# A change to a kernel

A Trainium2 kernel in raw Bass. Each change is traced through the code before it is run; then its result is given, and at the end why.

## The inputs

From the reference program:

~~~python
kernel_name = 'mk_recurrent_d4_jaxref_r8_a13bc9'
~~~

The reference program's inputs, by name, type and shape:

~~~text
L0_attn_x: float32 [4, 1024, 128]
L0_attn_fwd_in_proj_w: float32 [548, 128]
L0_attn_fwd_conv_w: float32 [288, 1, 4]
L0_attn_fwd_conv_b: float32 [288]
L0_attn_fwd_dt_bias: float32 [4]
L0_attn_fwd_A_log: float32 [4]
L0_attn_fwd_Dp: float32 [4]
L0_attn_fwd_norm_w: float32 [256]
L0_attn_fwd_out_proj_w: float32 [128, 256]
L0_attn_bwd_in_proj_w: float32 [548, 128]
L0_attn_bwd_conv_w: float32 [288, 1, 4]
L0_attn_bwd_conv_b: float32 [288]
L0_attn_bwd_dt_bias: float32 [4]
L0_attn_bwd_A_log: float32 [4]
L0_attn_bwd_Dp: float32 [4]
L0_attn_bwd_norm_w: float32 [256]
L0_attn_bwd_out_proj_w: float32 [128, 256]
L0_attn_layer_out_proj_w: float32 [128, 256]
L0_attn_layer_scale: float32 [128]
L0_ffn_w_fc: float32 [512, 128]
L0_ffn_b_fc: float32 [512]
L0_ffn_w_proj: float32 [128, 512]
L0_ffn_b_proj: float32 [128]
L1_attn_w_in: float32 [128, 384]
L1_attn_b_in: float32 [384]
L1_attn_w_out: float32 [128, 128]
L1_attn_b_out: float32 [128]
L1_ffn_W1: float32 [512, 128]
L1_ffn_b1: float32 [512]
L1_ffn_W2: float32 [128, 512]
L1_ffn_b2: float32 [128]
L1_ffn_scale: float32 []
L2_attn_Wqkv: float32 [128, 384]
L2_attn_bqkv: float32 [384]
L2_attn_Wproj: float32 [128, 128]
L2_attn_bproj: float32 [128]
L2_ffn_router_w: float32 [32, 128]
L2_ffn_router_bias: float32 [32]
L2_ffn_gate_w: float32 [32, 128, 128]
L2_ffn_up_w: float32 [32, 128, 128]
L2_ffn_down_w: float32 [32, 128, 128]
L2_ffn_sgate_w: float32 [512, 128]
L2_ffn_sup_w: float32 [512, 128]
L2_ffn_sdown_w: float32 [128, 512]
L3_attn_Wq: float32 [128, 128]
L3_attn_bq: float32 [128]
L3_attn_Wk: float32 [128, 128]
L3_attn_bk: float32 [128]
L3_attn_Wv: float32 [128, 128]
L3_attn_bv: float32 [128]
L3_attn_Wo: float32 [128, 128]
L3_attn_bo: float32 [128]
L3_ffn_W1: float32 [8, 128, 512]
L3_ffn_b1: float32 [8, 512]
L3_ffn_W2: float32 [8, 512, 128]
L3_ffn_b2: float32 [8, 128]
L3_ffn_Wr: float32 [128, 8]
L3_ffn_br: float32 [8]
~~~

## The kernel

This version passes the check below. Parts that the changes do not touch are left out, as marked.

~~~python
from contextlib import ExitStack, contextmanager
from dataclasses import dataclass
import math
import numpy as np
import concourse.bass as bass
from concourse import mybir
F32 = mybir.dt.float32
BF16 = mybir.dt.bfloat16
U32 = mybir.dt.uint32
I32 = mybir.dt.int32
ALU = mybir.AluOpType
ACT = mybir.ActivationFunctionType
X = mybir.AxisListType.X
P = 128
D = 128
BATCH, T = 4, 1024
NT = T // P
HALF = 512
# ... lines 19 to 21 left out
MH, MP, MS = 4, 64, 16
# ... lines 23 to 33 left out
NG = NH // GH
PARTS = 3
# ... lines 36 to 43 left out
E2, TOPK, SHARED = 32, 4, 4
E3 = 8
CH = HID // P
TILES2 = E2 + TOPK * BATCH * T // P
TILES3 = E3 + BATCH * T // P
TOK_TILES = BATCH * NT
ZERO_TILES = 8
# ... lines 51 to 57 left out
class Sequence:
    b: int
    x: object
    xn: object
    s_att: object
# ... lines 63 to 68 stand in the diff
    def cols(self, half):
        return self.xT[:, half * HALF:(half + 1) * HALF]
def build(nc, a, out):
    with ExitStack() as ctx:
# ... lines 73 to 81 stand in the diff
        s = sem_scope[0].enter_context(nc.semaphore(name))
        sems.append(s)
        return s
    @contextmanager
    def layer():
        sems.clear()
        with ExitStack() as scope:
            sem_scope[0] = scope
            yield
            with nc.Block() as block:
                @block.gpsimd
                def _(pool):
                    pool.dma_reset()
                    numbers = sorted(s.num for s in sems + pool_dma_sems)
                    starts = [k for k in numbers if k - 1 not in numbers]
                    ends = [k + 1 for k in numbers if k + 1 not in numbers]
                    for first, end in zip(starts, ends):
                        pool.sem_clear(range(first, end))
    def sb(c, name, shape, dt=F32):
        return c.enter_context(nc.sbuf_tensor(name, shape, dt))
    def ps(c, name, shape, dt=F32):
        return c.enter_context(nc.psum_tensor(name, shape, dt))
    def linker(eng, s):
        n = [0]
        def link(ins):
            n[0] += 1
            ins.then_inc(s, 1)
            eng.wait_ge(s, n[0])
        return link
    x_all = sb(ctx, "x", [P, BATCH, NT, D])
    ident = sb(ctx, "ident", [P, P])
    identb = sb(ctx, "identb", [P, P], BF16)
# ... lines 114 to 120 stand in the diff
    def weights(c, table, dt=F32):
        loads = []
        for name, shape in table:
            W[name] = sb(c, "w_" + name, shape, dt)
# ... lines 125 to 127 left out
    B, at = {}, 0
    bias_parts = sb(ctx, "bias_parts", [PARTS, BIAS_WIDTH], BF16)
    for name, width in BIASES:
        B[name] = bias_parts[:, at:at + width]
        at += width
    ones3 = sb(ctx, "ones3", [PARTS, P], BF16)
    ones_sq = sb(ctx, "ones_sq", [P, P], BF16)
    l3_base = sb(ctx, "l3_base", [P, D])
    negc_dram = nc.dram_tensor("negc_dram", [E3, D], F32, kind="Internal").ap()
# ... lines 137 to 144 stand in the diff
        link(dve.tensor_reduce(amax, v, X, ALU.max, apply_absolute_value=True))
        link(dve.tensor_scalar(amax, amax, 2.0 ** -126, None, ALU.max))
        link(dve.tensor_scalar(fill.bitcast(U32), amax.bitcast(U32), EXP_MASK, None, ALU.bitwise_and))
# ... lines 148 to 151 left out
    zero_filled = ctx.enter_context(nc.semaphore("zero_filled"))
    zero_stores = [(x2_rows, i) for i in range(0, TILES2, ZERO_TILES)] + [(x3_rows, i) for i in range(0, TILES3, ZERO_TILES)]
    def prepare(l0, load_list):
        ident8, dt_bias, wcomb, skip, neg_a, wfc_q, wpr_q = l0
        with ExitStack() as c:
# ... lines 157 to 172 left out
            rb1 = sb(c, "rb1", [P, E3, CH])
            ones8 = sb(c, "ones8", [E3, P])
            l3_b2 = sb(c, "p_l3_b2", [E3, D])
            l3_negc = sb(c, "l3_negc", [1, E3, D])
            brows = sb(c, "p_brows", [PARTS, BIAS_WIDTH])
            bsum = sb(c, "p_bsum", [PARTS, BIAS_WIDTH])
            bcut = sb(c, "p_bcut", [PARTS, 2, BIAS_WIDTH], BF16)
            psw = ps(c, "psw", [P, 2, 2, D])
            pst = ps(c, "pst", [P, 2, HID], BF16)
# ... lines 182 to 188 stand in the diff
                          (alog[:], a["alog"]), (dt_bias[:], a["dt_bias"])]
            n_loads = len(load_list) + len(once) + len(everywhere) + 1
            with nc.Block() as block:
                @block.sync
                def _(sp):
                    for dst, src in load_list + once:
                        sp.dma_start(dst[:], src).then_inc(loaded, 16)
# ... lines 196 to 205 stand in the diff
                        sp.dma_start(W["cw_xc"][MS:2 * MS, e, 2], taps_b[:, e], allow_slow_non_contiguous=True).then_inc(b_taps, 16)
                        sp.dma_start(W["cb_xc"][MS:2 * MS, e, 2:3], a["cb_b"][:, e:e + 1], allow_slow_non_contiguous=True).then_inc(b_taps, 16)
                    sp.wait_ge(b_taps, 64)
                    sp.wait_ge(ready, 2)
                    sp.dma_start(negc_dram.rearrange("(o e) d -> o e d", o=1), l3_negc[:]).then_inc(stored, 16)
                    sp.wait_ge(stored, 16)
                @block.gpsimd
                def _(pool):
                    pool.memset(zeros[:], 0.0)
                    pool.memset(ones_sq[:], 1.0)
                    pool.memset(ones3[:], 1.0)
                    pool.memset(ones_row[:], 1.0)
                    pool.memset(ones8[:], 1.0)
                    pool.memset(ones_col[:], 1.0)
                    pool.memset(eps_col[:], EPS).then_inc(filled, 1)
                @block.scalar
                def _(act):
                    act.wait_ge(loaded, 16 * n_loads)
                    act.activation(ea[:], alog[:], ACT.Exp).then_inc(exped, 1)
                    act.activation(rb1[:], b1[:], ACT.Relu).then_inc(exped, 1)
                @block.vector
                def _(dve):
                    link = linker(dve, dve_step)
# ... lines 229 to 234 stand in the diff
                    link(dve.tensor_tensor(brows[:], brows[:], bcut[:, 1], ALU.subtract))
                    link(dve.tensor_scalar(bsum[:], bcut[:, 0], ident[0:PARTS, 0:1], None, ALU.mult))
                    link(dve.scalar_tensor_tensor(bsum[:], bcut[:, 1], ident[0:PARTS, 1:2], bsum[:], ALU.mult, ALU.add))
                    link(dve.scalar_tensor_tensor(bias_parts[:], brows[:], ident[0:PARTS, 2:3], bsum[:], ALU.mult, ALU.add))
# ... lines 239 to 249 left out
                    dve.wait_ge(evac, 1)
# ... lines 251 to 277 left out
    def layer_norm(name, q, loads=()):
        x, xn, reverse = q.x, q.xn, q.xrT
        with ExitStack() as c:
# ... lines 281 to 284 left out
            step, centred, squared, sumsq, std, normed, turned, kept = (
                sem(name + n) for n in ("step", "centred", "squared", "sumsq", "std", "normed", "turned", "kept"))
            halves = [slice(0, NT // 2), slice(NT // 2, NT)]
# ... lines 288 to 293 left out
                    def _(sp):
                        for dst, src in loads:
                            sp.dma_start(dst[:], src).then_inc(loaded, 16)
                        sp.wait_ge(loaded, 16 * len(loads))
# ... lines 298 to 316 left out
                def _(act):
                    for i, ts in enumerate(halves):
                        act.wait_ge(centred, i + 1)
                        act.activation(sq[:, ts], xc[:, ts], ACT.Square).then_inc(squared, 1)
                    for i, ts in enumerate(halves):
                        act.wait_ge(sumsq, i + 1)
                        act.activation(sd[:, ts], ss[:, ts], ACT.Sqrt, scale=1.0 / D, bias=eps_col[:, 0:1]).then_inc(std, 1)
                    for i in range(2):
                        act.wait_ge(turned, i + 1)
                        act.copy(q.cols(i), psx[i][:]).then_inc(kept, 1)
                @block.tensor
                def _(pe):
                    for i, ts in enumerate(halves):
                        pe.wait_ge(normed, i + 1)
                        for t in range(NT)[ts]:
                            last = pe.transpose(psx[i][:, (t % (NT // 2)) * P:(t % (NT // 2) + 1) * P], xn[:, t], ident[:])
                        last.then_inc(turned, 1)
    def mamba_layer(seqs, l0):
        ident8, dt_bias, wcomb, skip, neg_a, wfc_q, wpr_q = l0
        n_ = "l0_"
        NU = 2 * BATCH
        NTILES = NU * NT
        HT = NT // 2
        R = 2 * MH
        NA = 2
# ... lines 342 to 403 left out
        order = [e for _, e in timed]
# ... lines 405 to 416 left out
        with ExitStack() as c:
# ... lines 418 to 444 left out
            gate = sb(c, n_ + "gate", [P, NT, D])
# ... lines 446 to 453 left out
            slots = [ps(c, f"{n_}job{i}", [P, 2, HALF]) for i in range(NA)]
# ... lines 455 to 458 left out
            halves = [slice(0, HT), slice(HT, NT)]
# ... lines 460 to 469 left out
            q_filled, q_tmp, q_done, hm_s, h_round, hq_s, s_gated, updated = (
# ... lines 471 to 493 left out
            with nc.Block() as block:
                @block.sync
                def _(sp):
                    for u in range(NU):
                        sp.wait_ge(silued, 3 * (u + 1))
                        if u >= 2:
                            sp.wait_ge(gs, NT * (u - 1))
                        sp.dma_start(bT[:, u % 2], cT[MS:2 * MS, u % 2]).then_inc(b_moved[u % 2], 16)
                @block.tensor
                def _(pe):
                    pe.wait_ge(zeroed, 5)
                    for e in order:
# ... lines 506 to 562 left out
                        elif kind == "ts_raw":
                            b = e[1]
                            pe.wait_ge(*freed_of("ln_turn", b))
                            for t in range(NT):
                                for d, src in ((0, xnT2), (1, xrT2)):
                                    first = t * R + d * MH
# ... lines 569 to 648 left out
                        elif kind == "fin":
                            _, m0, tiles = e
# ... lines 651 to 1005 left out
    def attention_layer(layer, seqs, loads, x_slots=None):
# ... lines 1007 to 1009 left out
        rows = max_rows + PARTS
# ... lines 1011 to 1017 left out
        STEPS = 24
# ... lines 1019 to 1028 left out
        ahead = max_events(0)
# ... lines 1030 to 1089 left out
        order, done, put = list(prelude), 0, 0
# ... lines 1091 to 1111 left out
        at = {}
# ... lines 1113 to 1129 left out
        with ExitStack() as c:
# ... lines 1131 to 1146 left out
                gate = sb(c, n + "gate", [P, NT, D])
                prod = sb(c, n + "prod", [P, NT // 2, D])
# ... lines 1149 to 1157 left out
                turned_f = sb(c, n + "turned", [P, 2, HALF])
# ... lines 1159 to 1176 left out
                summed = sem(n + "summed")
# ... lines 1178 to 1191 left out
            with nc.Block() as block:
# ... lines 1193 to 1302 left out
                def _(pe):
# ... lines 1304 to 1309 left out
                    for e in order:
                        kind = e[0]
                        if kind == "max":
# ... lines 1313 to 1319 left out
                            width = hi - lo
# ... lines 1321 to 1542 left out
                def _(dve):
# ... lines 1544 to 1547 left out
                    for e in order:
# ... lines 1549 to 1552 left out
                        if kind == "max":
                            _, G, qi, piece, h0, per = e
                            width = min((qi + 1) * P, (piece + 1) * HALF) - piece * HALF
# ... lines 1556 to 1621 left out
                        elif kind == "outer":
# ... lines 1623 to 1625 left out
                            to, base = (w2, "l1_w2") if which else (w1, "l1_w1")
# ... lines 1627 to 1636 left out
    def project_out(n, q, att, wo, bo, gate=None):
        x, s_att = q.x, q.s_att
        with ExitStack() as c:
# ... lines 1640 to 1642 left out
            prod = sb(c, n + "po_prod", [P, NT, D])
            turned, kept, done, stored, gated = (sem(n + "po_" + s) for s in ("turned", "kept", "done", "stored", "gated"))
            with nc.Block() as block:
                @block.tensor
                def _(pe):
                    for t in range(NT):
                        ins = pe.transpose(ps1[:, t * P:(t + 1) * P], att[:, t], ident[:])
                    ins.then_inc(turned, 1)
                    pe.wait_ge(kept, 1)
                    for t in range(NT):
                        pe.matmul(ps2[:, t], attT[:, t * P:(t + 1) * P], wo[:], start=True, stop=False)
                        ins = pe.matmul(ps2[:, t], ones3[:], bo, start=False, stop=True)
                    ins.then_inc(done, 1)
                @block.scalar
                def _(act):
                    act.wait_ge(turned, 1)
                    act.copy(attT[:], ps1[:]).then_inc(kept, 1)
                    if gate is None:
                        act.wait_ge(done, 1)
                        act.copy(s_att[:], ps2[:]).then_inc(stored, 1)
                if gate is not None:
                    @block.vector
                    def _(dve):
                        dve.wait_ge(done, 1)
                        dve.tensor_tensor(prod[:], ps2[:], gate[:], ALU.mult).then_inc(gated, 1)
                        dve.wait_ge(gated, 1)
                        dve.tensor_tensor(x[:], x[:], prod[:], ALU.add)
# ... lines 1670 to 1683 left out
    def route(n, xnT_all, router, rbias, rank, k_best, slots, experts, shares=None):
        n_e, n_tiles, N = rank.shape[-1], experts.shape[-1], TOK_TILES
        per = HALF // N
        with ExitStack() as c:
# ... lines 1688 to 1693 left out
            before = sb(c, n + "before", [P, n_e, N])
            count = sb(c, n + "count", [P, 4, n_e])
            slot_f = sb(c, n + "slot_f", [P, k_best, N])
            later = sb(c, n + "later", [1, n_tiles, n_e])
# ... lines 1698 to 1701 left out
            made, shifted, exped, step, picked, counted, masked = (
                sem(n + k) for k in ("made", "shifted", "exped", "rstep", "picked", "counted", "masked"))
            tiles, upto, first, one = (count[:, i] for i in range(4))
            with nc.Block() as block:
                @block.gpsimd
                def _(pool):
                    pool.memset(within[:, :, 1:], 1.0)
                    pool.memset(within[:, :, 0:1], 0.0).then_inc(masked, 1)
                @block.tensor
                def _(pe):
                    for t in range(N):
                        pe.matmul(psl[:, t], xnT_all[:, t // NT, t % NT * P:(t % NT + 1) * P], router[:], start=True, stop=False)
                        ins = pe.matmul(psl[:, t], ones3[:], rbias, start=False, stop=True)
                    ins.then_inc(made, 1)
                    pe.wait_ge(picked, 1)
                    for e in range(0, n_e, per):
                        es = slice(e, min(e + per, n_e))
                        flat = taken[:, es].rearrange("p e t -> p (e t)")
                        pe.matmul(psc[0][:, es].rearrange("p e t -> p (e t)"), W["earlier"][:], flat, start=True, stop=True)
                        ins = pe.matmul(psc[1][:, es].rearrange("p e t -> p (e t)"), ones_sq[:], flat, start=True, stop=True)
                    ins.then_inc(counted, 1)
                @block.scalar
                def _(act):
                    act.wait_ge(shifted, 1)
                    act.activation(pr[:], pr[:], ACT.Exp).then_inc(exped, 1)
                @block.vector
                def _(dve):
# ... lines 1729 to 1773 left out
                    link(dve.tensor_tensor(later[:], upto[0:1].unsqueeze(1).to_broadcast([1, n_tiles, n_e]),
                                           bcast(W["tile_ids"][:, 0:n_tiles], n_e), ALU.is_le))
                    link(dve.tensor_reduce(tile_e[:], later[:], X, ALU.add))
                    dve.tensor_scalar(experts[:], tile_e[:], n_e - 1.0, None, ALU.min)
    def place(pool, q, rows, slots):
# ... lines 1779 to 1802 stand in the diff
            h = sb(c, n + "h", [P, 4, P if gated else HID])
            pst = [ps(c, f"{n}pst{i}", [P, HALF]) for i in range(2)]
            psu = [ps(c, f"{n}psu{i}", [P, HALF]) for i in range(4)]
# ... lines 1806 to 1813 stand in the diff
                at = it * body + half * hb
                return view[:, at:at + hb] if isinstance(at, int) else view[:, bass.ds(at, hb)]
            with nc.Block() as block:
                @block.sync
                def _(sp):
                    def steps(it):
                        at = it * body
                        ids = experts[0:1, at:at + body] if isinstance(at, int) else experts[0:1, bass.ds(at, body)]
                        _, chosen = nc.values_load_multi_w_load_instructions(
                            ids, engines=[mybir.EngineType.SP], min_val=0, max_val=n_e - 1)
                        for k in range(body):
                            wait(sp, dn_made, it * body + k + 1 - body)
                            e = bass.ds(chosen[k], 1)
                            sp.dma_start(w[:, k], weights[e].rearrange("e p k -> p (e k)")).then_inc(w_loaded[k], 16)
                            if not gated:
                                sp.dma_start(negc[:, k], negc_dram[e]).then_inc(w_loaded[k], 16)
                    steps(0)
                    with sp.Fori(1, iters) as it:
                        steps(it)
                @block.gpsimd
# ... lines 1834 to 1845 stand in the diff
                        p2 = it * pairs + q
                        if 2 * q % hb == 0:
                            pe.wait_ge(x_loaded[2 * q // hb], 16 * (it + 1))
# ... lines 1849 to 1855 stand in the diff
                        if k % 2 == 0:
                            pe.wait_ge(x_kept, it * pairs + k // 2 + 1)
                        pe.wait_ge(w_loaded[k], (16 if gated else 32) * (it + 1))
                        wait(pe, h_ready, s - 3)
# ... lines 1860 to 1862 left out
                        ins.then_inc(up_made, 1)
                    def room(it, q):
                        wait(pe, y_out, it * pairs + q - 1)
                    def down(it, k):
                        s = it * body + k
                        wait(pe, h_ready, s + 1)
# ... lines 1869 to 1876 left out
                        ins.then_inc(dn_made, 1)
# ... lines 1878 to 1897 left out
                def _(act):
                    def load(it, half):
                        act.dma_start(xs[:, half], half_tiles(x_view, it, half)).then_inc(x_loaded[half], 16)
                    def keep(it, q, ahead):
                        p2 = it * pairs + q
# ... lines 1903 to 1909 stand in the diff
                        for k in range(body):
                            s = it * body + k
                            if k % 2 == 0 and k // 2 + 1 < pairs:
                                keep(it, k // 2 + 1, ahead)
                            wait(act, up_made, s + 1)
                            if gated:
                                wait(act, h_ready, s - 3)
                                act.activation(sg[:, k % 4], psu[k % 4][:, 0:P], ACT.Silu).then_inc(sg_ready, 1)
                            else:
                                wait(act, dn_made, s - 3)
                                for m in range(CH):
# ... lines 1921 to 1926 stand in the diff
                    with act.Fori(1, iters - 1) as it:
                        steps(it)
                    steps(iters - 1, ahead=False)
                @block.vector
# ... lines 1931 to 1942 stand in the diff
                        for k in range(body):
                            s = it * body + k
                            if gated:
# ... lines 1946 to 1951 stand in the diff
                        room(it, pairs - 1)
                    steps(0, None)
                    with dve.Fori(1, iters) as it:
                        steps(it, it - 1)
                    keep(iters - 1, pairs - 1)
    def between_layers(seqs2, seqs3, slots, shares, loads):
        n_ = "b_"
        NR, NB = 3, 5
        PER = NT // 4
# ... lines 1961 to 1984 left out
        order = [e for _, e in sorted(timed, key=lambda v: v[0])]
# ... lines 1986 to 1990 left out
        at, seen = {}, {}
# ... lines 1992 to 1994 left out
        with ExitStack() as c:
            back = sb(c, n_ + "back", [P, NB, TOPK, PER, D])
# ... lines 1997 to 1999 left out
            gate = sb(c, n_ + "gate", [P, NT, D])
            prod = sb(c, n_ + "prod", [P, PER, D])
# ... lines 2002 to 2008 left out
            den = sb(c, n_ + "den", [P, NT, NH])
            att = sb(c, n_ + "att", [P, NT, D])
# ... lines 2011 to 2016 stand in the diff
                                      "qk_sub", "exped", "kv_made", "kv_s", "ones_s"))
            ln_sum, ln_centre, ln_square, ln_var, ln_std, ln_norm = (
                sem(n_ + k) for k in ("ln_sum", "ln_centre", "ln_square", "ln_var", "ln_std", "ln_norm"))
            back_s = [sem(f"{n_}back{i}") for i in range(NB)]
# ... lines 2021 to 2035 left out
            with nc.Block() as block:
                @block.sync
                def _(sp):
                    for dst, src in loads:
                        sp.dma_start(dst[:], src).then_inc(loaded, 16)
                    sp.wait_ge(loaded, 16 * len(loads))
                @block.gpsimd
                def _(pool):
                    pool.memset(v[:, :, D:D + 1], 1.0).then_inc(ones_s, 1)
                    for e in order:
                        if e[0] == "gather":
                            _, b, q = e
                            k_at = at[e]
                            if k_at >= NB:
                                pool.wait_ge(summed, k_at - NB + 1)
                            for t in range(PER):
                                for k in range(TOPK):
                                    fetch(pool, back[:, k_at % NB, k, t], y2_rows, slots[:, k], b * NT + q * PER + t, back_s[k_at % NB])
# ... lines 2054 to 2122 left out
                def _(act):
                    for e in order:
# ... lines 2125 to 2127 left out
                        if kind == "sh":
# ... lines 2129 to 2131 left out
                            act.activation(sg[:, i % 2], slot_of(e)[:, 0], ACT.Silu).then_inc(sg_s, 1)
                        elif kind == "so":
                            if b >= 2:
                                act.wait_ge(gate_s, 4 * (b - 1))
                            act.copy(acc[:, b % 2].rearrange("p t d -> p (t d)"), flat(e)).then_inc(ring_a, 1)
                        elif kind == "gate":
                            act.wait_ge(summed, at[e] + 1)
                            if b:
                                act.wait_ge(prod_s, 4 * (b - 1) + e[2] + 1)
                            act.activation(gate[:, tiles_of(e[2])], acc[:, b % 2, tiles_of(e[2])], ACT.Silu).then_inc(gate_s, 1)
                        elif kind == "ln_square":
                            act.wait_ge(ln_centre, b + 1)
                            act.activation(sq[:], seqs3[b].xn, ACT.Square).then_inc(ln_square, 1)
                        elif kind == "ln_std":
                            act.wait_ge(ln_var, b + 1)
                            act.activation(sd, ss, ACT.Sqrt, scale=1.0 / D, bias=eps_col[:, 0:1]).then_inc(ln_std, 1)
                        elif kind == "ln_turn":
                            act.copy(seqs3[b].xT, flat(e)).then_inc(ring_a, 1)
# ... lines 2150 to 2163 left out
                            act.copy(attT[:], flat(e)).then_inc(ring_a, 1)
                        elif kind == "out_proj":
                            act.copy(seqs3[b].s_att.rearrange("p t d -> p (t d)"), flat(e)).then_inc(ring_a, 1)
# ... lines 2167 to 2172 stand in the diff
                            _, _, m, half = e
                            if b:
                                dve.wait_ge(*made("so", b - 1))
# ... lines 2176 to 2178 left out
                        elif kind == "comb":
# ... lines 2180 to 2182 left out
                            dve.wait_ge(back_s[i % NB], 16 * PER * TOPK * (i // NB + 1))
                            for k in range(TOPK):
# ... lines 2185 to 2190 left out
                                else:
                                    ins.then_inc(summed, 1)
                        elif kind == "upd":
                            ts = tiles_of(e[2])
                            dve.wait_ge(gate_s, at[e] + 1)
                            if at[e]:
                                dve.wait_ge(updated, at[e])
                            dve.tensor_tensor(prod[:], seqs2[b].s_att[:, ts], gate[:, ts], ALU.mult).then_inc(prod_s, 1)
                            dve.wait_ge(prod_s, at[e] + 1)
                            dve.tensor_tensor(seqs2[b].x[:, ts], seqs2[b].x[:, ts], prod[:], ALU.add).then_inc(updated, 1)
                        elif kind == "ln_sum":
                            dve.wait_ge(updated, 4 * (b + 1))
# ... lines 2203 to 2243 left out
    def linear_attention(q, beside):
        n, xT = f"a3{q.b}_", q.xT
        with ExitStack() as c0:
            att = sb(c0, n + "att", [P, NT, D])
            with ExitStack() as c:
# ... lines 2249 to 2258 left out
                made, freed, v_out, exped, kv_s, kvb_s, turned, kept, y_s, y_out, step, ones_s = (
                    sem(n + s) for s in ("made", "freed", "v_out", "exped", "kv_s", "kvb_s", "turned", "kept",
                                         "y_s", "y_out", "step", "ones_s"))
                with nc.Block() as block:
                    @block.gpsimd
                    def _(pool):
                        pool.memset(v[:, :, D:D + 1], 1.0).then_inc(ones_s, 1)
                        beside(pool)
                    @block.tensor
                    def _(pe):
# ... lines 2269 to 2284 left out
                        for p2 in range(NT // 2):
                            if p2 >= 2:
                                pe.wait_ge(y_out, p2 - 1)
# ... lines 2288 to 2292 left out
                    def _(dve):
# ... lines 2294 to 2302 left out
                        dve.tensor_scalar(kv[:, D:], W["head_ones"][:], pskv[:, D:D + 1], None, ALU.mult).then_inc(kvb_s, 1)
                        for p2 in range(NT // 2):
# ... lines 2305 to 2309 left out
                            dve.tensor_tensor(att[:, ts].rearrange("p t (h e) -> p t h e", e=DH),
                                              y[:, :, 0:D].rearrange("p t (h e) -> p t h e", e=DH), bcast(den[:, ts], DH), ALU.mult
                                              ).then_inc(y_out, 1)
                    @block.scalar
                    def _(act):
                        for t in range(NT):
                            act.wait_ge(freed, t + 1)
                            act.copy(v[:, t, 0:D], ring[t % 2][:, 2 * D:3 * D]).then_inc(v_out, 1)
                            act.activation(qk[:, t], qk[:, t], ACT.Exp).then_inc(exped, 1)
# ... lines 2319 to 2361 stand in the diff
                                     ("cw_xc", [P, 2, 3, TAPS]), ("cb_xc", [P, 2, 3]), ("block_mask", [P, INNER])])
        loads += weights(c, [("sel_head", [PARTS * SLOT, 2 * MH * P]), ("sel_group", [PARTS * SLOT, 2 * P])], BF16)
# ... lines 2364 to 2367 left out
        with layer():
            mamba_layer([Sequence(b, x_all[:, b], None, None, None) for b in every], l0)
        with nc.Block() as block:
            @block.sync
            def _(sp):
                sp.wait_ge(zero_filled, 16 * len(zero_stores))
    with ExitStack() as c:
        loads = weights(c, [("l1_wqkv", [P, 3 * D]), ("l1_bq", [P, 1]), ("l1_bk", [P, 1]), ("l1_wo", [P, D]),
                            ("l1_w1", [P, HID]), ("l1_b1", [P, CH]), ("l1_w2", [P, CH, D]), ("l1_scale", [1, 1])])
        xn, xnT = sb(c, "l1_xn", [P, 2, NT, D]), sb(c, "l1_xnT", [P, 2, T])
        with layer():
            attention_layer(1, [Sequence(b, x_all[:, b], xn[:, b % 2], None, xnT[:, b % 2]) for b in every], loads)
    with ExitStack() as c:
        first = weights(c, [("l2_router", [P, E2]), ("rank32", [P, E2]), ("tile_ids", [1, TILES2])])
        xn_all, xnT_all, s_first = sb(c, "l2_xn", [P, BATCH, NT, D]), sb(c, "l2_xnT", [P, BATCH, T]), sb(c, "l2_s", [P, NT, D])
        slots, shares = sb(c, "l2_slots", [P, TOPK, TOK_TILES], U32), sb(c, "l2_shares", [P, TOPK, TOK_TILES])
        experts = sb(c, "l2_experts", [1, TILES2], I32)
        seqs = [Sequence(b, x_all[:, b], xn_all[:, b], xn_all[:, b - 1] if b else s_first[:], xnT_all[:, b]) for b in every]
# ... lines 2386 to 2389 left out
        with ExitStack() as c2:
            loads = weights(c2, [("l2_wqkv", [P, 5 * D]), ("l2_bqk", [P, 4]), ("l2_wo", [P, D])])
            with layer():
                attention_layer(2, seqs, loads, slots)
        with layer():
# ... lines 2395 to 2403 stand in the diff
            route("r3_", xnT3, W["l3_router"], B["l3_rbias"], W["rank8"], 1, slots3, experts3)
# ... lines 2405 to 2414 stand in the diff
    sel_head = np.zeros((PARTS, SLOT, 2, MH, P), f4)
    sel_group = np.zeros((PARTS, SLOT, 2, MH, SLOT), f4)
    block = np.zeros((MH, SLOT, MH, MP), f4)
# ... lines 2418 to 2424 left out
    at = np.arange(P)
# ... lines 2426 to 2432 left out
    for _ in range(PARTS):
# ... lines 2434 to 2449 left out
def layouts(i):
# ... lines 2451 to 2496 left out
    gate = np.concatenate([i["L2_ffn_gate_w"].transpose(0, 2, 1), shared(i["L2_ffn_sgate_w"])])
    up = np.concatenate([i["L2_ffn_up_w"].transpose(0, 2, 1), shared(i["L2_ffn_sup_w"])])
    down = np.concatenate([i["L2_ffn_down_w"].transpose(0, 2, 1), i["L2_ffn_sdown_w"].T.reshape(SHARED, P, D)])
    experts = np.concatenate([gate, up, down], 2)
# ... lines 2501 to 2509 left out
    rows = {"b_fc": i["L0_ffn_b_fc"], "b_proj": i["L0_ffn_b_proj"],
# ... lines 2511 to 2527 left out
~~~

## The check

Each version is built for the chip and then run in the instruction-level simulator with its race detector on. The run must end, and the outputs must be finite and agree with the reference within bounds. A version can fail by a data race, a semaphore race, a deadlock, NaN or inf, wrong values, a read of memory that it has not written, or a refusal by the build. The simulator fills memory that was never written with NaN and refuses most reads of bytes that still belong to an earlier tile.

## Change 1, to the kernel above

~~~diff
--- before.py
+++ after.py
@@ -63,6 +63,7 @@
     xnT: object
     xrT: object = None
     pad: int = 0
+    rows: object = None
     @property
     def xT(self):
         return self.xnT[:, self.pad:self.pad + T]
@@ -73,9 +74,8 @@
         build_program(nc, a, out, ctx)
 def build_program(nc, a, out, ctx):
     placed = [ctx.enter_context(nc.semaphore(f"placed{b}")) for b in range(BATCH)]
-    fetched = [ctx.enter_context(nc.semaphore(f"fetched{k}")) for k in range(TOPK)]
     y_stored = [ctx.enter_context(nc.semaphore(f"y_stored{i}")) for i in range(2)]
-    pool_dma_sems = [*placed, *fetched, *y_stored]
+    pool_dma_sems = [*placed, *y_stored]
     sems = []
     sem_scope = [ctx]
     def sem(name):
@@ -114,7 +114,8 @@
     ones_row = sb(ctx, "ones_row", [1, P])
     ones_col = sb(ctx, "ones_col", [P, 1])
     eps_col = sb(ctx, "eps_col", [P, 1])
-    zeros = sb(ctx, "zeros", [P, D])
+    zeros = sb(ctx, "zeros", [P, D + 1])
+    partition = sb(ctx, "partition", [P, 1])
     def tile_cols(ap, t):
         return ap[:, t * P:(t + 1) * P]
     W = {}
@@ -137,8 +138,9 @@
     q_parts_dram = nc.dram_tensor("q_parts_dram", [2, PARTS, DH, NH, T], BF16, kind="Internal").ap()
     k_parts_dram = nc.dram_tensor("k_parts_dram", [2, PARTS, DH, NH, T], BF16, kind="Internal").ap()
     x2_rows, y2_rows, x3_rows, y3_rows = (
-        nc.dram_tensor(name, (tiles * P, D), F32, kind="Internal").ap()
-        for name, tiles in (("x2_rows", TILES2), ("y2_rows", TILES2), ("x3_rows", TILES3), ("y3_rows", TILES3)))
+        nc.dram_tensor(name, (tiles * P, width), F32, kind="Internal").ap()
+        for name, tiles, width in (("x2_rows", TILES2, D), ("y2_rows", TILES2, D), ("x3_rows", TILES3, D + 1),
+                                   ("y3_rows", TOK_TILES + 1, D)))
     m_parts_dram = nc.dram_tensor("m_parts_dram", [2, PARTS * GH * NT // 2, P], BF16, kind="Internal").ap()
     def quantise(dve, link, src, amax, fill, tmp, dst):
         v = src.rearrange("p (g k) -> p g k", k=QB)
@@ -182,7 +184,7 @@
             psc = ps(c, "psc", [1, E3 * D])
             psb = ps(c, "psb", [P, D])
             loaded, dve_step, filled, ready, exped = (sem("p_" + n) for n in ("loaded", "dve_step", "filled", "ready", "exped"))
-            evac, stored, b_taps = sem("p_evac"), sem("p_stored"), sem("p_b_taps")
+            evac, stored, b_taps, no_token = sem("p_evac"), sem("p_stored"), sem("p_b_taps"), sem("p_no_token")
             once = [(wb, a["wb"]), (brows, a["bias_rows"]), (opw, a["opw"]), (wl, a["wl"]), (normw, a["normw"]),
                     (wfc, a["wfc"]), (wpr, a["wpr"]), (ident, a["ident"]), (w2, a["l3_w2"]), (b1, a["l3_b1"]), (l3_b2, a["l3_b2"])]
             everywhere = [(lscale[:], a["lscale"]), (dp[:], a["dp"]),
@@ -196,10 +198,11 @@
                     sp.dma_start(x_all[:], a["x"].rearrange("b (t p) d -> p b t d", p=P)).then_inc(loaded, 16)
                     for dst, src in everywhere:
                         sp.dma_start(dst, src.partition_broadcast(P)).then_inc(loaded, 16)
-                    sp.wait_ge(filled, 1)
+                    sp.wait_ge(no_token, 1)
                     for rows, i in zero_stores:
+                        width = rows.shape[1]
                         sp.dma_start(rows.rearrange("(i p) d -> p i d", p=P)[:, i:i + ZERO_TILES],
-                                     zeros[:].unsqueeze(1).to_broadcast([P, ZERO_TILES, D])).then_inc(zero_filled, 16)
+                                     zeros[:, 0:width].unsqueeze(1).to_broadcast([P, ZERO_TILES, width])).then_inc(zero_filled, 16)
                     sp.wait_ge(loaded, 16 * n_loads)
                     taps_b = a["cw_b"].rearrange("(e k c) -> c e k", e=2, k=TAPS)
                     for e in range(2):
@@ -229,6 +232,9 @@
                     dve.wait_ge(loaded, 16 * n_loads)
                     dve.wait_ge(filled, 1)
                     dve.tensor_copy(identb[:], ident[:])
+                    link(dve.tensor_reduce(partition[:], W["earlier"][:], X, ALU.add))
+                    link(dve.tensor_scalar(partition[:], partition[:], -1.0, P - 1.0, ALU.mult, ALU.add))
+                    dve.tensor_scalar(zeros[:, D:D + 1], partition[:], float(BATCH * T), None, ALU.add).then_inc(no_token, 1)
                     link(dve.tensor_copy(bcut[:, 0], brows[:]))
                     link(dve.tensor_tensor(brows[:], brows[:], bcut[:, 0], ALU.subtract))
                     link(dve.tensor_copy(bcut[:, 1], brows[:]))
@@ -1779,24 +1785,26 @@
         for k in range(slots.shape[1]):
             for t in range(NT):
                 at = q.b * NT + t
-                pool.indirect_dma_start(rows, bass.IndirectOffsetOnAxis(slots[:, k, at:at + 1], 0), q.xn[:, t], None,
+                pool.indirect_dma_start(rows, bass.IndirectOffsetOnAxis(slots[:, k, at:at + 1], 0), q.rows[:, t], None,
                                         bounds_check=rows.shape[0] - 1).then_inc(placed[q.b], 16)
         pool.wait_ge(placed[q.b], 16 * slots.shape[1] * NT)
     def fetch(pool, dst, rows, slots, t, arrived):
         pool.indirect_dma_start(dst, None, rows, bass.IndirectOffsetOnAxis(slots[:, t:t + 1], 0),
                                 bounds_check=rows.shape[0] - 1).then_inc(arrived, 16)
-    def expert_tiles(n, gated, weights, n_e, body, experts, x_rows, y_rows):
+    def expert_tiles(n, gated, weights, n_e, body, experts, x_rows, y_rows, base=None):
         n_tiles = experts.shape[-1]
         iters, pairs, hb = n_tiles // body, body // 2, body // 2
         lag = 2
         width = weights.shape[-1]
+        stores = 16 if base is None else 16 * hb
         def wait(eng, s, value):
             if not isinstance(value, int) or value > 0:
                 eng.wait_ge(s, value)
         with ExitStack() as c:
             w = sb(c, n + "w", [P, body, width])
             negc = None if gated else sb(c, n + "negc", [1, body, D])
-            xs = sb(c, n + "xs", [P, 2, hb, D])
+            xs = sb(c, n + "xs", [P, 2, hb, x_rows.shape[1]])
+            ids = None if base is None else sb(c, n + "ids", [P, 2, hb], U32)
             y = sb(c, n + "y", [P, 2, hb, D])
             xsT = sb(c, n + "xsT", [P, 2, 2, P])
             sg = sb(c, n + "sg", [P, 4, P]) if gated else None
@@ -1806,8 +1814,8 @@
             psd = [ps(c, f"{n}psd{i}", [P, HALF]) for i in range(2)]
             w_loaded = [sem(f"{n}w_loaded{k}") for k in range(body)]
             x_loaded = [sem(f"{n}x_loaded{i}") for i in range(2)]
-            turned, x_kept, up_made, sg_ready, h_ready, dn_made, y_out = (
-                sem(n + k) for k in ("turned", "x_kept", "up_made", "sg_ready", "h_ready", "dn_made", "y_out"))
+            turned, x_kept, up_made, sg_ready, h_ready, dn_made, y_out, ids_kept = (
+                sem(n + k) for k in ("turned", "x_kept", "up_made", "sg_ready", "h_ready", "dn_made", "y_out", "ids_kept"))
             x_view = x_rows.rearrange("(i p) d -> p i d", p=P)
             y_view = y_rows.rearrange("(i p) d -> p i d", p=P)
             def half_tiles(view, it, half):
@@ -1834,12 +1842,23 @@
                 def _(pool):
                     def store(it, half):
                         pool.wait_ge(y_out, it * pairs + (half + 1) * hb // 2)
-                        pool.dma_start(half_tiles(y_view, it, half), y[:, half]).then_inc(y_stored[half], 16)
-                    with pool.Fori(0, iters) as it:
-                        for half in range(2):
-                            store(it, half)
+                        if base is None:
+                            pool.dma_start(half_tiles(y_view, it, half), y[:, half]).then_inc(y_stored[half], 16)
+                        else:
+                            for j in range(hb):
+                                pool.indirect_dma_start(y_rows, bass.IndirectOffsetOnAxis(ids[:, half, j:j + 1], 0), y[:, half, j], None,
+                                                        bounds_check=y_rows.shape[0] - 1).then_inc(y_stored[half], 16)
+                    if base is None:
+                        with pool.Fori(0, iters) as it:
+                            for half in range(2):
+                                store(it, half)
+                    else:
+                        for it in range(iters):
+                            for half in range(2):
+                                pool.wait_ge(ids_kept, 2 * it + half + 1)
+                                store(it, half)
                     for half in range(2):
-                        pool.wait_ge(y_stored[half], 16 * iters)
+                        pool.wait_ge(y_stored[half], stores * iters)
                 @block.tensor
                 def _(pe):
                     def turn(it, q):
@@ -1849,7 +1868,7 @@
                         wait(pe, x_kept, p2 - 1)
                         for k in range(2):
                             at = 2 * q + k
-                            ins = pe.transpose(pst[q % 2][:, k * P:(k + 1) * P], xs[:, at // hb, at % hb], ident[:])
+                            ins = pe.transpose(pst[q % 2][:, k * P:(k + 1) * P], xs[:, at // hb, at % hb, 0:D], ident[:])
                         ins.then_inc(turned, 1)
                     def up(it, k):
                         s = it * body + k
@@ -1903,7 +1922,7 @@
                         act.wait_ge(turned, p2 + 1)
                         wait(act, up_made, 2 * p2 - 2)
                         act.copy(xsT[:, q % 2], pst[q % 2][:, 0:2 * P].rearrange("p (k i) -> p k i", k=2)).then_inc(x_kept, 1)
-                        if ahead and 2 * (q + 1) % hb == 0:
+                        if ahead and base is None and 2 * (q + 1) % hb == 0:
                             load(it + 1, 2 * q // hb)
                     def steps(it, ahead=True):
                         keep(it, 0, ahead)
@@ -1921,6 +1940,9 @@
                                     ins = act.activation(h[:, k % 4, m * P:(m + 1) * P], psu[k % 4][:, m * P:(m + 1) * P], ACT.Relu,
                                                          bias=w[:, k, HID + m:HID + m + 1])
                                 ins.then_inc(h_ready, 1)
+                            if ahead and base is not None and k % hb == hb - 1:
+                                act.wait_ge(ids_kept, 2 * it + k // hb + 1)
+                                load(it + 1, k // hb)
                     for half in range(2):
                         load(0, half)
                     steps(0)
@@ -1931,12 +1953,21 @@
                 def _(dve):
                     def room(it, q):
                         if 2 * q % hb == 0:
-                            wait(dve, y_stored[2 * q // hb], it * 16)
+                            wait(dve, y_stored[2 * q // hb], it * stores)
+                    def keep_ids(it, half):
+                        wait(dve, y_stored[half], it * stores)
+                        dve.wait_ge(x_loaded[half], 16 * (it + 1))
+                        dve.tensor_copy(ids[:, half], xs[:, half, :, D]).then_inc(ids_kept, 1)
                     def keep(it, q):
                         half = 2 * q // hb
                         dve.wait_ge(dn_made, it * body + 2 * q + 2)
                         at = 2 * q % hb
-                        dve.tensor_copy(y[:, half, at:at + 2], psd[q % 2][:, 0:2 * D].rearrange("p (k d) -> p k d", k=2)).then_inc(y_out, 1)
+                        made_y = psd[q % 2][:, 0:2 * D].rearrange("p (k d) -> p k d", k=2)
+                        if base is None:
+                            dve.tensor_copy(y[:, half, at:at + 2], made_y).then_inc(y_out, 1)
+                        else:
+                            dve.tensor_tensor(y[:, half, at:at + 2], made_y, base[:].unsqueeze(1).to_broadcast([P, 2, D]), ALU.add
+                                              ).then_inc(y_out, 1)
                     def steps(it, before):
                         if before is not None:
                             keep(before, pairs - 1)
@@ -1946,6 +1977,8 @@
                                 wait(dve, sg_ready, s + 1)
                                 wait(dve, dn_made, s - 3)
                                 dve.tensor_tensor(h[:, k % 4], sg[:, k % 4], psu[k % 4][:, P:2 * P], ALU.mult).then_inc(h_ready, 1)
+                            if base is not None and k % hb == 1:
+                                keep_ids(it, k // hb)
                             if k >= lag and (k - lag) % 2 == 1:
                                 room(it, (k - lag) // 2)
                                 keep(it, (k - lag) // 2)
@@ -2011,6 +2044,7 @@
             attT = sb(c, n_ + "attT", [P, T])
             slots_ps = [ps(c, f"{n_}job{i}", [P, 2, HALF]) for i in range(NR)]
             pskv = ps(c, n_ + "pskv", [P, D + 1])
+            token = sb(c, n_ + "token", [P, 2, BATCH, NT])
             total, nmean, ss, sd, rstd = (ln[:, i] for i in range(5))
             (loaded, ring_made, ring_v, ring_a, sg_s, summed, gate_s, prod_s, updated, link_s, qk_sub, exped, kv_made, kv_s, ones_s) = (
                 sem(n_ + k) for k in ("loaded", "ring_made", "ring_v", "ring_a", "sg_s", "summed", "gate_s", "prod_s", "updated", "link",
@@ -2167,6 +2201,12 @@
                 @block.vector
                 def _(dve):
                     link = linker(dve, link_s)
+                    dve.memset(token[:, 0], 1.0)
+                    link(dve.memset(token[:, 1], float(P)))
+                    flat_token = token[:].rearrange("p k b t -> p k (b t)")
+                    link(dve.tensor_tensor_scan(flat_token[:, 1], flat_token[:, 0], flat_token[:, 1], -float(P), ALU.mult, ALU.add))
+                    for q in seqs3:
+                        dve.tensor_scalar(q.rows[:, :, D], token[:, 1, q.b], partition[:], None, ALU.add)
                     for e in order:
                         kind, b = e[0], e[1]
                         if kind == "sh":
@@ -2319,43 +2359,46 @@
                         act.wait_ge(turned, 1)
                         act.copy(qT[:], psq[:]).then_inc(kept, 1)
             project_out(n, q, att, W["l3_wo"], B["l3_bo"])
-    def top1_combine(q, slots, x_out):
-        n, x, s_att = f"e3{q.b}_", q.x, q.s_att
-        first = q.b * NT
-        slots = slots[:, :, first:first + NT]
+    def finish(seqs, y_rows, out):
+        n, halves = "f_", 2 * len(seqs)
+        HT = NT // 2
         with ExitStack() as c:
-            back = sb(c, n + "back", [P, NT, D])
-            gate = sb(c, n + "gate", [P, NT, D])
-            prod = sb(c, n + "prod", [P, NT, D])
-            summed, gate_s, step, updated, stored = (sem(n + k) for k in ("summed", "gate_s", "step", "updated", "stored"))
-            halves = [slice(0, NT // 2), slice(NT // 2, NT)]
+            y = sb(c, n + "y", [P, halves, HT, D])
+            gate = sb(c, n + "gate", [P, 2, HT, D])
+            prod = sb(c, n + "prod", [P, 2, HT, D])
+            warm = sb(c, n + "warm", [P, 1])
+            y_loaded = [sem(f"{n}y_loaded{i}") for i in range(halves)]
+            gate_s, prod_s, updated, stored, warm_s = (sem(n + k) for k in ("gate_s", "prod_s", "updated", "stored", "warm_s"))
+            def half_of(view, i):
+                return view[:, i % 2 * HT:(i % 2 + 1) * HT]
             with nc.Block() as block:
-                @block.gpsimd
-                def _(pool):
-                    for t in range(NT):
-                        fetch(pool, back[:, t], y3_rows, slots[:, 0], t, fetched[2 * t // NT])
+                @block.sync
+                def _(sp):
+                    for i in range(halves):
+                        sp.dma_start(y[:, i], y_rows[i * HT * P:(i + 1) * HT * P].rearrange("(t p) d -> p t d", p=P)).then_inc(y_loaded[i], 16)
+                    for i in range(halves):
+                        q = seqs[i // 2]
+                        sp.wait_ge(updated, i + 1)
+                        sp.dma_start(half_of(out[q.b].rearrange("(t p) d -> p t d", p=P), i), half_of(q.x, i)).then_inc(stored, 16)
+                    sp.wait_ge(stored, 16 * halves)
+                @block.scalar
+                def _(act):
+                    act.activation(warm[:], eps_col[:], ACT.Silu).then_inc(warm_s, 1)
+                    for i in range(halves):
+                        act.wait_ge(y_loaded[i], 16)
+                        if i >= 2:
+                            act.wait_ge(prod_s, i - 1)
+                        act.activation(gate[:, i % 2], y[:, i], ACT.Silu).then_inc(gate_s, 1)
                 @block.vector
                 def _(dve):
-                    link = linker(dve, step)
-                    for i, ts in enumerate(halves):
-                        dve.wait_ge(fetched[i], 8 * NT)
-                        dve.tensor_tensor(back[:, ts], back[:, ts], l3_base[:].unsqueeze(1).to_broadcast([P, NT // 2, D]), ALU.add
-                                          ).then_inc(summed, 1)
-                    for i, ts in enumerate(halves):
+                    for i in range(halves):
+                        q = seqs[i // 2]
                         dve.wait_ge(gate_s, i + 1)
-                        link(dve.tensor_tensor(prod[:, ts], s_att[:, ts], gate[:, ts], ALU.mult))
-                        dve.tensor_tensor(x[:, ts], x[:, ts], prod[:, ts], ALU.add).then_inc(updated, 1)
-                @block.scalar
-                def _(act):
-                    for i, ts in enumerate(halves):
-                        act.wait_ge(summed, i + 1)
-                        act.activation(gate[:, ts], back[:, ts], ACT.Silu).then_inc(gate_s, 1)
-                @block.sync
-                def _(sp):
-                    for i, ts in enumerate(halves):
-                        sp.wait_ge(updated, i + 1)
-                        sp.dma_start(x_out[:, ts], x[:, ts]).then_inc(stored, 16)
-                    sp.wait_ge(stored, 32)
+                        if i >= 2:
+                            dve.wait_ge(updated, i - 1)
+                        dve.tensor_tensor(prod[:, i % 2], half_of(q.s_att, i), gate[:, i % 2], ALU.mult).then_inc(prod_s, 1)
+                        dve.wait_ge(prod_s, i + 1)
+                        dve.tensor_tensor(half_of(q.x, i), half_of(q.x, i), prod[:, i % 2], ALU.add).then_inc(updated, 1)
     every = range(BATCH)
     with ExitStack() as c:
         loads = common + weights(c, [("wz", [P, 2, INNER]), ("wxc", [P, 2, 3 * P]), ("wdt", [P, 2, MH]),
@@ -2395,9 +2438,9 @@
             expert_tiles("t2_", True, a["l2_experts"], E2, 8, experts, x2_rows, y2_rows)
         loads = weights(c, [("l2_shared", [P, SHARED, 3 * D]), ("l3_wqkv", [P, 3 * D]), ("l3_wo", [P, D]), ("head_mask", [P, D]),
                             ("head_ones", [P, NH]), ("l3_router", [P, E3]), ("rank8", [P, E3])])
-        xn3, xnT3, s3 = (sb(c, "l3_xn", [P, BATCH, NT, D]), sb(c, "l3_xnT", [P, BATCH, T]), sb(c, "l3_s_att", [P, BATCH, NT, D]))
+        xn3, xnT3, s3 = (sb(c, "l3_xn", [P, BATCH, NT, D + 1]), sb(c, "l3_xnT", [P, BATCH, T]), sb(c, "l3_s_att", [P, BATCH, NT, D]))
         slots3, experts3 = sb(c, "l3_slots", [P, 1, TOK_TILES], U32), sb(c, "l3_experts", [1, TILES3], I32)
-        seqs3 = [Sequence(b, x_all[:, b], xn3[:, b], s3[:, b], xnT3[:, b]) for b in every]
+        seqs3 = [Sequence(b, x_all[:, b], xn3[:, b, :, 0:D], s3[:, b], xnT3[:, b], rows=xn3[:, b]) for b in every]
         with layer():
             between_layers(seqs, seqs3, slots, shares, loads)
         with layer():
@@ -2405,10 +2448,9 @@
         with layer():
             linear_attention(seqs3[-1], lambda pool: [place(pool, q, x3_rows, slots3) for q in seqs3])
         with layer():
-            expert_tiles("t3_", False, a["l3_experts"], E3, 4, experts3, x3_rows, y3_rows)
-        for q in seqs3:
-            with layer():
-                top1_combine(q, slots3, out[q.b].rearrange("(t p) d -> p t d", p=P))
+            expert_tiles("t3_", False, a["l3_experts"], E3, 8, experts3, x3_rows, y3_rows, l3_base)
+        with layer():
+            finish(seqs3, y3_rows, out)
 def constants():
     f4, bf = np.float32, mybir.dt.np(BF16)
     c = {"ident": np.eye(P, dtype=f4)}
~~~

### Trace

1. The hunks in order.
 - `Sequence` gains `rows`. `fetched` leaves `pool_dma_sems`.
 - `zeros` becomes [P, 129] and `partition` [P, 1] is new.
 - `x3_rows` is 129 wide. `y3_rows` becomes (TOK_TILES + 1) * P = 4224 rows in token order.
 - `prepare`: a new `no_token` semaphore, width-dependent zero stores, and three DVE instructions that make `partition` and `zeros[:, D]`.
 - `place` scatters `q.rows`.
 - `expert_tiles` gains `base`, `ids`, `ids_kept`, a scatter store, a later load and a base add.
 - `between_layers` gains `token`.
 - `top1_combine` becomes `finish`.
 - `xn3` is 129 wide, and t3 uses body 8.

2. Is `partition` really p? The passing matmul over `W["earlier"]` counts earlier tokens, so row p holds ones for columns after p and sums to 127 - p. Then -1 * (127 - p) + 127 = p. None of the later `weights` tables lists `earlier`, so it belongs to `common`, which heads the loads of `prepare`; the table itself is left out. DVE waits `loaded` first. Both writes of `partition` go through `link`, so each read follows a wait.

3. Who writes `zeros[:, D]`? Pool memsets all 129 columns, and DVE waits `filled` 1 before overwriting column 128 with 4096 + p. SP waits `no_token` 1, which follows both. x2 stores take `zeros[:, 0:128]`, x3 stores all 129. There are 20 + 5 stores, and the count comes from `len(zero_stores)`.

4. Token numbers: ones and 128s are scanned from -128, which gives 0, 128, ..., 3968. The first memset precedes the linked one on a FIFO engine, and the scan follows that wait. Adding `partition` gives b * 1024 + t * 128 + p in `q.rows[:, :, D]`. The layer norm writes columns 0:D, so nothing collides. `finish` reads `(t p)` over 512 rows per half, the same numbering.

5. Does every caller of `place` have `rows`? `seqs3` sets it. The layer-2 `seqs` does not. Whether `attention_layer` calls `place` stands in omitted lines, so that stays open.

6. t3 loops: 40 tiles, body 8, so iters 5, pairs 4, hb 4, stores 64. `keep_ids` runs at k = 1 (half 0) and k = 5 (half 1), so `ids_kept` is 2 * it + half + 1. ACT loads at k = 3 and k = 7, waiting for the same value. The turns of half 0 (q = 0, 1) were awaited by `keep` at k = 0, and those of half 1 (q = 2, 3) by k = 4. So `xs` is overwritten after both readers, on every trip with `ahead`.

7. Can the new waits circle? First trip: y_stored is skipped at 0, and x_loaded 16 comes from the opening loads. Middle trip, it = 2: `keep_ids(2, 0)` needs y_stored[0] 128, thus y_out 4 * 1 + 2 = 6, which DVE made at k = 5 of trip 1. `keep_ids(2, 1)` needs y_out 8, made by `keep(1, 3)` at the start of trip 2. Loads for trip 2 need ids_kept 3 and 4, both from trip 1. ACT at k = 7 needs dn_made s - 3, that is pairs 0 and 1 of the trip, whose PSUM room looks back two pairs. Last trip: `ahead=False`, and the final `keep(4, 3)` gives y_out 20, the value pool awaits. Pool ends at 64 * 5 = 320. The chain advances; the omitted PE order is the same function t2 already runs at body 8.

8. Are `ids` and `y` safe? Pool waits ids_kept and y_out before each scatter. DVE rewrites either only after y_stored[half] has the full it * 64, when all four scatters have landed. No wait takes an intermediate count, as the Trainium skill asks for DMA semaphores.

9. New operands: the base add has one PSUM input and one SBUF broadcast, output SBUF. The Trainium skill's page on PSUM allows VectorE one tensor input from PSUM. The id copy converts exact integers below 2^24. The largest id is 4096 + 127 = 4223, equal to the bounds check.

10. Do unordered scatters hit the same row? Token rows are unique. Padding rows of any tile write 4096 + p. The 40 tiles hold 4096 tokens, so 1024 rows are padding, and tiles past the last used one are wholly padding. Two such tiles in one half send writes to rows 4096 to 4223 with no wait between their DMAs. The Trainium skill's DMA page says that issuing on one queue does not order them. `finish` loads rows 0 to 4095 only, so these bytes reach no output. Within a single DMA the rows differ by partition. Whether the detector resolves rows of an indirect destination is not printed: scatters to `x3_rows` also run unordered, but on distinct rows, so they do not settle it.

11. `finish`: gate[i % 2] is rewritten after prod_s i - 1, and prod[i % 2] after updated i - 1, so for i = 2 both need the work of half 0. For i = 7 the values are 6. The in-place x add waits prod_s i + 1. Eight stores end at 128. `l3_base` was added once, before Silu, as in the removed code. All `fetched` uses shown went with the removed block.

12. Space: if HID is 512, w grows by about 16 KiB, and xs, y and negc by some 2 KiB each. The visible residents at t3 come to roughly 170 KiB of 208, with omitted tables not counted.

13. Weighing. Values, counts and waits agree on all printed lines. The riskiest new access is the scatter into `y_rows` by `ids`; its token rows are guarded by `pool.wait_ge(ids_kept, 2 * it + half + 1)` and by the `it * stores` waits. The dump rows are a real unordered double write to bytes nobody reads, and a detector that resolves indirect rows would report it as a data race; that is the first rival. An unseen layer-2 call of `place` is the second. The forecast is a narrow pass.

Verdict before the run: it passes the check (chance of passing: 57 in 100).

### Result

The version failed with a data race.

~~~text
RaceCondition: Single-core race (core 0)
WRITE(y3_rows) without proper synchronization with prior op WRITE(y3_rows) that updates y_stored1 to 16, but this WRITE only waited on y_stored1 >= 0 since its last clear or decrement (320 increments before that are not counted). Both are SDMA packets (numbered per (queue, engine) ring, over the whole run, in the order their producers registered them): prior is packet #332 on SWDGE queue 0 (qPoolDynamic) engine 10; current is packet #335 on SWDGE queue 0 (qPoolDynamic) engine 10: same ring (engine 10), but no packet from #332 up to (not including) #335 carries DMB or WB, and a bit on the later [cut]
Prior Instruction I-29384 :  PL DMACopy out=[dt.float32@y3_rows_set:[[128, 4224], [1, 128]]] in=[dt.float32@t3_y_set+512:[[1024, 128], [1, 128]], dt.uint32@t3_ids_set+4:[[8, 128], [1, 1]], R[Pool_val_4223_29382]] queue=qPoolDynamic mode=Copy oob_is_err=True cce_op=AluOpType.bypass single_packet=False ant_dge_precooked=False  update:S[y_stored1]+=16
Current Instruction I-29393 :  PL DMACopy out=[dt.float32@y3_rows_set:[[128, 4224], [1, 128]]] in=[dt.float32@t3_y_set+896:[[1024, 128], [1, 128]], dt.uint32@t3_ids_set+7:[[8, 128], [1, 1]], R[Pool_val_4223_29391]] queue=qPoolDynamic mode=Copy oob_is_err=True cce_op=AluOpType.bypass single_packet=False ant_dge_precooked=False  update:S[y_stored1]+=16
~~~

## Trying a fix

Step 10 found this fault. In y_stored1's message, `ids+4` and `ids+7` are slots j = 0 and 3 of half 1, first trip; the 320 uncounted increments are t2's. On engine 10, packet #335 rewrites what #332 wrote: the shared padding row `4096 + p`. Each in-flight slot needs its own dump rows.

~~~diff
--- before.py
+++ after.py
@@ -141,5 +141,5 @@
         nc.dram_tensor(name, (tiles * P, width), F32, kind="Internal").ap()
         for name, tiles, width in (("x2_rows", TILES2, D), ("y2_rows", TILES2, D), ("x3_rows", TILES3, D + 1),
-                                   ("y3_rows", TOK_TILES + 1, D)))
+                                   ("y3_rows", TOK_TILES + ZERO_TILES, D)))
     m_parts_dram = nc.dram_tensor("m_parts_dram", [2, PARTS * GH * NT // 2, P], BF16, kind="Internal").ap()
     def quantise(dve, link, src, amax, fill, tmp, dst):
@@ -235,5 +235,5 @@
                     link(dve.tensor_reduce(partition[:], W["earlier"][:], X, ALU.add))
                     link(dve.tensor_scalar(partition[:], partition[:], -1.0, P - 1.0, ALU.mult, ALU.add))
-                    dve.tensor_scalar(zeros[:, D:D + 1], partition[:], float(BATCH * T), None, ALU.add).then_inc(no_token, 1)
+                    dve.tensor_scalar(zeros[:, D:D + 1], partition[:], float(2 * BATCH * T), None, ALU.add).then_inc(no_token, 1)
                     link(dve.tensor_copy(bcut[:, 0], brows[:]))
                     link(dve.tensor_tensor(brows[:], brows[:], bcut[:, 0], ALU.subtract))
@@ -1806,4 +1806,5 @@
             xs = sb(c, n + "xs", [P, 2, hb, x_rows.shape[1]])
             ids = None if base is None else sb(c, n + "ids", [P, 2, hb], U32)
+            caps = None if base is None else sb(c, n + "caps", [P, 2, hb])
             y = sb(c, n + "y", [P, 2, hb, D])
             xsT = sb(c, n + "xsT", [P, 2, 2, P])
@@ -1815,4 +1816,5 @@
             w_loaded = [sem(f"{n}w_loaded{k}") for k in range(body)]
             x_loaded = [sem(f"{n}x_loaded{i}") for i in range(2)]
+            capped = sem(n + "capped")
             turned, x_kept, up_made, sg_ready, h_ready, dn_made, y_out, ids_kept = (
                 sem(n + k) for k in ("turned", "x_kept", "up_made", "sg_ready", "h_ready", "dn_made", "y_out", "ids_kept"))
@@ -1958,5 +1960,5 @@
                         wait(dve, y_stored[half], it * stores)
                         dve.wait_ge(x_loaded[half], 16 * (it + 1))
-                        dve.tensor_copy(ids[:, half], xs[:, half, :, D]).then_inc(ids_kept, 1)
+                        dve.tensor_tensor(ids[:, half], xs[:, half, :, D], caps[:, half], ALU.min).then_inc(ids_kept, 1)
                     def keep(it, q):
                         half = 2 * q // hb
@@ -1984,4 +1986,9 @@
                                 keep(it, (k - lag) // 2)
                         room(it, pairs - 1)
+                    if base is not None:
+                        for k in range(body):
+                            dve.tensor_scalar(caps[:, k // hb, k % hb:k % hb + 1], partition[:], float(BATCH * T + k * P), None, ALU.add
+                                              ).then_inc(capped, 1)
+                        dve.wait_ge(capped, body)
                     steps(0, None)
                     with dve.Fori(1, iters) as it:
~~~

Token ids stay below 4096, so `ALU.min` leaves them alone; padding, now 8192 + p, becomes 4096 + 128k + p for slot k. The largest is 5119, the new bound. The eight slots never share a row, and a slot's next trip waits for its half's full `it * stores`. Scatters stay in flight together. New are 32 bytes per partition and one semaphore. Later trips and `finish`, not reached by the failing run, may hide another fault. Chance of passing: 80 in 100.

The patched version passed the check.

The run confirms that, with eight dump blocks, all trips and `finish` pass; it was not run on a chip. This cures the fault: colliding writes get separate rows, with no added wait between scatters and no part of the change given up. `TOK_TILES + ZERO_TILES` is enough because `body` does not exceed `ZERO_TILES`. By the rule, completion waits between the scatters would also serve; that was not run.

## Why change 1 failed

The rule that decides the case: within one ring, a write after an earlier write is not ordered, so two DMAs in flight need disjoint rows or a completion wait. Step 10 names the page that gives it. Before the change, `half_tiles(y_view, it, half)` protected these lines: each tile, padding included, was stored to its own rows.

On a chip the double write is real, but these are plain copies and `finish` reads rows 0 to 4095 only. No output would be harmed (not run); only the checker objects.

The trace in hindsight. Step 10 found the fault, and its remark that the scatters to `x3_rows` "do not settle it" is true, but they settle half of it. `place` issues its scatters into one tensor with no wait between them, and the kernel before the change passed. A detector that took the whole tensor as destination would have refused that kernel. One that skips indirect destinations would have passed it too; the failure rules that out, and the patched version's pass agrees that rows are resolved.

The false step is 13: it weighed a real unordered double write, which the check counts as a failure, as a likely pass.

Step 10 was also too narrow in looking at wholly empty tiles in one half. The partly filled last tiles of two experts can collide as well, and so can tiles of different halves, since no wait orders the scatters of half 1 after those of half 0 in the same trip. The message's pair is not the one that step 10 described: 4096 tokens need at least 32 tiles, so tiles 4 and 7 of the first trip are not past the last used one.

Step 5's open suspicion, layer-2 `seqs` without `rows`, is cleared: the patch leaves that line alone and the patched version passes, whereas indexing a `rows` of None would have stopped the build.

To carry over. When a scatter sends padding to dump rows, check that the dump rows are distinct across all scatters that may be in flight together, not only within one DMA: an unread row still counts as a data race for the checker.
